# A change to a kernel

A Trainium2 kernel in raw Bass. Each change is traced through the code before it is run; then its result is given, and at the end why.

## The inputs

From the reference program:

~~~python
kernel_name = 'mk_xattn_seq_d1_seqx_r4_088bf2'
_drawn_inputs = setup_inputs
def setup_inputs(seed: int=0):
    np.random.seed(seed)
    _w = jnp.asarray
    def _rec_inputs():
        import jax
        import jax.numpy as jnp
        _rk = jax.random.key(seed)
        x = -0.000719 + 1.001 * jax.random.normal(jax.random.fold_in(_rk, 1), (8, 112, 320), jnp.float32)
        _lenS = 112 - jax.random.randint(jax.random.fold_in(_rk, 7), (8,), 0, max(1, 112 // 4) + 1, jnp.int32)
        _lenS2 = 375 - jax.random.randint(jax.random.fold_in(_rk, 8), (8,), 0, max(1, 375 // 4) + 1, jnp.int32)
        _ctx_2048P = jax.random.normal(jax.random.fold_in(_rk, 11), (8, 16, 512), jnp.float32)
        _ctx_2048c = jax.random.dirichlet(jax.random.fold_in(_rk, 511), 0.3 * jnp.ones((16,), jnp.float32), (8, 375))
        _ctx_2048t = jnp.einsum('bsk,bkd->bsd', _ctx_2048c, _ctx_2048P)
        _ctx_2048t = _ctx_2048t * jax.lax.rsqrt(jnp.mean(jnp.square(_ctx_2048t)) + 1e-12) * 0.953939
        ctx_2048 = 0.00257118 + 0.99863 * (_ctx_2048t + 0.3 * jax.random.normal(jax.random.fold_in(_rk, 611), (8, 375, 512), jnp.float32))
        fside_S_0 = jax.random.uniform(jax.random.fold_in(_rk, 12), (112,), jnp.float32, 0.0, 0.999706)
        return (x, ctx_2048, fside_S_0)
    x, ctx_2048, fside_S_0 = _rec_inputs()
    def _L0_xattn_setup():
        import jax, jax.numpy as jnp
        import numpy as np
        HEADS = 20
        NUM_TOKENS = 4
        IP_SCALE = 1.0
        SEM_SCALE = 0.5
        RESCALE = 1.0
        EPS = 1e-12
        def _l2norm(x, axis=-1):
            n = jnp.sqrt(jnp.sum(x * x, axis=axis, keepdims=True))
            return x / jnp.maximum(n, EPS)
        key = jax.random.key(seed)
        ks = jax.random.split(key, 10)
        B, S, C = (2, 256, 320)
        T, E = (81, 512)
        inp = {'hidden_states': jax.random.normal(ks[0], (B, S, C), jnp.float32), 'encoder_hidden_states': jax.random.normal(ks[1], (B, T, E), jnp.float32), 'spatial_mask': jax.random.uniform(ks[2], (S,), jnp.float32), 'W_q': jax.random.normal(ks[3], (C, C), jnp.float32) * C ** (-0.5), 'W_k': jax.random.normal(ks[4], (E, C), jnp.float32) * E ** (-0.5), 'W_v': jax.random.normal(ks[5], (E, C), jnp.float32) * E ** (-0.5), 'W_k_ip': jax.random.normal(ks[6], (E, C), jnp.float32) * E ** (-0.5), 'W_v_ip': jax.random.normal(ks[7], (E, C), jnp.float32) * E ** (-0.5), 'W_out': jax.random.normal(ks[8], (C, C), jnp.float32) * C ** (-0.5), 'b_out': jnp.zeros((C,), jnp.float32)}
        return inp
    _L0_xattn_all = _L0_xattn_setup()
    _L0_xattn_in = {k: v for k, v in _L0_xattn_all.items() if k in ('W_q', 'W_k', 'W_v', 'W_k_ip', 'W_v_ip', 'W_out', 'b_out')}
    del _L0_xattn_all
    return {'x': x, 'ctx_2048': ctx_2048, 'fside_S_0': fside_S_0, 'L0_xattn_W_q': _L0_xattn_in['W_q'], 'L0_xattn_W_k': _L0_xattn_in['W_k'], 'L0_xattn_W_v': _L0_xattn_in['W_v'], 'L0_xattn_W_k_ip': _L0_xattn_in['W_k_ip'], 'L0_xattn_W_v_ip': _L0_xattn_in['W_v_ip'], 'L0_xattn_W_out': _L0_xattn_in['W_out'], 'L0_xattn_b_out': _L0_xattn_in['b_out']}
def setup_inputs(seed=0):
    import zlib
    import numpy as np
    out = dict(_drawn_inputs(seed))
    spreads = {'L0_xattn_b_out': (0.0, 0.1)}
    factors = {}
    for name, (base, spread) in spreads.items():
        noise = np.random.default_rng([zlib.crc32(name.encode()), seed]).standard_normal(out[name].shape)
        drawn = base * np.exp(spread * noise) if base else spread * noise
        out[name] = jnp.asarray(drawn.astype(out[name].dtype))
    for name, factor in factors.items():
        out[name] = (out[name] * factor).astype(out[name].dtype)
    return out
~~~

## The kernel

This version passes the check below. Parts that the changes do not touch are left out, as marked.

~~~python
import numpy as np
import concourse.bass as bass
from concourse import mybir
from contextlib import ExitStack
B, S, C, E = 8, 112, 320, 512
NTOK, NIP = 375, 4
T = NTOK - NIP
H, D = 20, 16
NG = 5
TP = 384
KW = T + 1
KH = KW // 2
KT = 2 * TP
IP0 = KW
EPS = 1e-12
NP = NTOK + 1
MV = 22
ROWS = (128, 128, T - 256)
CW = (128, 128, 64)
GOFF = (0, 384, 640)
STACK = ((0, 3), (1, 2), (2, 1))
FILLS = 16
MT, MT0 = 7, 2
REST = 10
KQ = (len(STACK) + 6) * 16
def spread(core, *others):
    keyed = []
    for w, units in enumerate((core,) + others):
        keyed += [((k + 0.5) / len(units), w, u) for k, u in enumerate(units)]
    return [u for _, _, u in sorted(keyed, key=lambda t: (t[0], t[1]))]
def master_schedule():
    def split(b):
        return [("E", b, 0), ("El", b, 0), ("E", b, 1), ("El", b, 1)]
    qs = [("q", c, n) for n in range(2) for c in range(3)]
# ... lines 35 to 39 left out
    for b in range(B):
        last = b + 1 == B
# ... lines 42 to 67 left out
        for r in range(NG):
            g = NG * b + r
            mm, maxes = maxes[:counts[r]], maxes[counts[r]:]
            st = [("St", g + 1, c) for c in range(3)] if g + 1 < NG * B else []
            core = st[0:2] + [("gram", g, 0)] + st[2:3] + [("gram", g, 1), ("gram", g, 2)]
            core += [("pv", g - 1)] if g else []
            if r == NG - 1 and not last:
                core = core[2:3] + core[0:1] + core[4:5] + core[1:2] + core[5:6] + core[3:4] + core[6:]
            units = spread(core, side[r], mm)
            if r == 3 and not last:
                units = units[:MT if b else MT0] + [("mT", n)] + units[MT if b else MT0:]
# ... lines 79 to 87 left out
RING = ("K", "G", "V", "T", "pT", "cT", "o", "max", "mT")
NR = 3
PRO = ("q", "kip", "vip", "qip")
def heads(b, i):
    return slice(0, H) if b < B - 1 else (slice(0, 12), slice(12, H))[i]
def build(nc, xT, xr, ctxT, mask, wq, wk, wv, wkip, wvip, wout, bout, ident_d, hm_q, hm_v, krow, out):
    f32, bf16 = mybir.dt.float32, mybir.dt.bfloat16
    ALU = mybir.AluOpType
    ACT = mybir.ActivationFunctionType
    AX = mybir.AxisListType
    order = master_schedule()
    seq = {u: n for n, u in enumerate([u for u in order if u[0] in RING])}
    posp = {u: n for n, u in enumerate([u for u in order if u[0] in PRO])}
    kd = nc.dram_tensor("kd", [2, 3, C, TP], bf16, kind="Internal").ap()
    qd = nc.dram_tensor("qd", [2, 3, 4, C, S], bf16, kind="Internal").ap()
    vd = nc.dram_tensor("vd", [B, NIP, C], f32, kind="Internal").ap()
    ctx = ExitStack()
    with ctx:
        def sb(name, shape, dt=f32):
            return ctx.enter_context(nc.sbuf_tensor(name, shape, dt))
        def sem(name):
            return ctx.enter_context(nc.semaphore(name))
        f32r = mybir.dt.float32r
        qst = [sb(f"qst{i}", [99, H, S], bf16) for i in range(3)]
        kst = [sb(f"kst{i}", [99, H, TP], bf16) for i in range(3)]
        et = sb("et", [128, 4, NP])
        eh = [sb(f"eh{i}", [128, 4, NP], f32r) for i in range(2)]
        el = [sb(f"el{i}", [128, 4, NP], f32r) for i in range(2)]
# ... lines 116 to 119 left out
        wvl = sb("wvl", [128, 4, C], f32r)
        wq_s = sb("wq_s", [128, 3, C])
        wo_s = sb("wo_s", [128, 3, C])
        Gh = [sb(f"Gh{i}", [128, 768], bf16) for i in range(2)]
        Gl = [sb(f"Gl{i}", [128, 768], bf16) for i in range(2)]
        Vt = [sb(f"Vt{i}", [128, 3, H, MV]) for i in range(2)]
        big = sb("big", [128, 6 * 3 * 448])
        ks = sb("ks", [128, 3, KT + KH + TP - KW], bf16)
        qs2 = sb("qs2", [128, 3, 448], bf16)
        kr = sb("kr", [128, KT + KH])
        ET_IP = sb("ET_IP", [128, 4, B * NIP])
        kipT = sb("kipT", [128, 3, B * NIP])
        vip = sb("vip", [B * NIP, C])
        Sip = sb("Sip", [S, B, H * NIP])
        sq = sb("sq", [128, 4, B * NIP])
        nip = sb("nip", [S, B * NIP])
        vr = [sb(f"vr{i}", [H * NIP, C]) for i in range(2)]
        xs = [sb(f"xs{i}", [S, C]) for i in range(2)]
        bias = sb("bias", [S, C])
        mask_s = sb("mask_s", [S, 1])
        ident = sb("ident", [128, 128])
        ones = sb("ones", [128, S])
        hq = sb("hq", [128, 3, H])
        hv = sb("hv", [H * NIP, C])
# ... lines 144 to 147 left out
        OT = [sb(f"OT{i}", [128, NG, S]) for i in range(2)]
        R = sb("R", [S, H, 32])
# ... lines 150 to 160 left out
        res = [sb(f"res{i}", [S, C]) for i in range(2)]
        ksf = ks[:, :, :].rearrange("p j n -> p (j n)")
        qs = [ksf[:, 1344 * i:1344 * i + 1344].rearrange("p (j n) -> p j n", j=3) for i in range(2)] + [qs2[:, :, :]]
        eb = [big[:, 1344 * i:1344 * (i + 1)] for i in range(3)]
        wb = [big[:, 1344 * (i + 3):1344 * (i + 4)] for i in range(3)]
        xT_s = big[:, 0:3 * 896].rearrange("p (c n) -> p c n", c=3)
        kblk = big[:, 0:1920].rearrange("p (c b k) -> p c b k", c=3, b=B)
        qT = big[:, 5248:5248 + 2688].rearrange("p (c n) -> p c n", c=3)
        wkip_s = big[:, 2688:2688 + 1280].rearrange("p (c n) -> p c n", c=4)
        wvip_s = big[:, 3968:3968 + 1280].rearrange("p (c n) -> p c n", c=4)
        wk_s = Vt[0][:, :, :, :].rearrange("p a b c -> p (a b c)")[:, 0:4 * C].rearrange("p (c n) -> p c n", c=4)
        wv_s = Vt[1][:, :, :, :].rearrange("p a b c -> p (a b c)")[:, 0:4 * C].rearrange("p (c n) -> p c n", c=4)
        P = [ctx.enter_context(nc.psum_tensor(f"P{i}", [128, 512], f32)) for i in range(2)]
        Y = [ctx.enter_context(nc.psum_tensor(f"Y{i}", [128, 512], f32)) for i in range(2)]
        O = ctx.enter_context(nc.psum_tensor("O", [128, 512], f32))
        PR = [ctx.enter_context(nc.psum_tensor(f"PR{i}", [128, 512], f32)) for i in range(NR)]
# ... lines 177 to 189 left out
        s_pa = sem("s_pa")
        s_kb = sem("s_kb")
        s_sq = sem("s_sq")
        s_nq = sem("s_nq")
# ... lines 194 to 196 left out
        s_kr = [sem(f"s_kr{i}") for i in range(3)]
        s_vw = sem("s_vw")
        s_vr = [sem(f"s_vr{i}") for i in range(2)]
        s_vb = sem("s_vb")
        s_xr = [sem(f"s_xr{i}") for i in range(2)]
# ... lines 202 to 209 left out
        s_mr = [sem(f"s_mr{i}") for i in range(2)]
        s_st = sem("s_st")
        s_exp = sem("s_exp")
        s_2e = sem("s_2e")
        s_wr = sem("s_wr")
        s_gram = sem("s_gram")
        s_P = sem("s_P")
        s_S = sem("s_S")
        s_o = sem("s_o")
        s_pv = sem("s_pv")
        s_ot = sem("s_ot")
# ... lines 221 to 228 left out
        s_xb = sem("s_xb")
# ... lines 230 to 233 left out
        def transposed(b, n):
            cut = 3 if b == B - 1 else 4
            return (0, cut) if n == 0 else (cut, NG)
        def filled(eng, u):
            eng.wait_ge(s_ring, seq[u] + 1)
        def freed(eng, n):
            eng.wait_ge(s_free[n % NR], n // NR + 1)
        block = ctx.enter_context(nc.Block())
        def written(b):
            return 64 * b
        def q_written(eng, slots=2):
            for n in range(slots):
                eng.wait_ge(s_qw[n], 16 * 2)
        @block.sync
        def _(sp):
            def load_q(b):
                o = 0
                for i, n in STACK:
                    for _ in range(n):
                        sp.dma_start(qst[b % 3][o:o + D, :, :].rearrange("d h s -> d (h s)"),
                                     qd[b // 4, i, b % 4].rearrange("(d h) s -> d (h s)", d=D)).then_inc(s_kr[b % 3], 16)
                        o += D
            def load_k(b):
                o = 0
                for i, n in STACK:
                    sp.dma_start(kst[b % 3][o:o + D * n, :, :].rearrange("d h t -> d (h t)"),
                                 kd[b % 2, 0:n].rearrange("j (d h) t -> (j d) (h t)", d=D)).then_inc(s_kr[b % 3], 16)
                    o += D * n
            def load_e(b):
                if b < B:
                    filled(sp, ("K", b - 1, 2))
                    sp.dma_start(et[:, :, :], ctxT[b]).then_inc(s_et, 16)
# ... lines 266 to 275 left out
                    for c in range(4)]
            ip += [(wkip_s, wkip.rearrange("(c p) n -> p c n", p=128)), (hq[:, :, :], hm_q),
                     (wvip_s, wvip.rearrange("(c p) n -> p c n", p=128))]
            rest = [(kst[i][96:99, :, :], krow.rearrange("r (h t) -> r h t", h=H)) for i in range(3)]
            rest += [(ident[:, :], ident_d), (hv[:, :], hm_v), (mask_s[:, :], mask), (bias[:, :], bout.partition_broadcast(S))]
            rest += [(wo_s[0:CW[c], c, :], wout[128 * c:128 * c + CW[c], :]) for c in range(3)]
            assert len(rest) == REST
            for u in order:
                if u[0] == "q":
                    c, n, w, k = u[1], u[2], CW[u[1]], posp[u] % 3
                    if posp[u] == 5:
                        load_e(1)
                    sp.wait_ge(s_spl, posp[u] + 1)
                    sp.dma_start(qd[n, :, :, 128 * c:128 * c + w, :].rearrange("j b p s -> p (j b) s"),
                                 qs[k][0:w, :, :].rearrange("p j (b s) -> p (j b) s", b=4)).then_inc(s_qw[k], 16)
                    if posp[u] < 2:
                        for dst, src in (ip[:4], ip[4:])[posp[u]]:
                            sp.dma_start(dst, src).then_inc(s_wi, 16)
                    else:
                        now, rest = rest[:3], rest[3:]
                        for dst, src in now:
                            sp.dma_start(dst, src).then_inc(s_w, 16)
                if u == ("vip",):
                    sp.wait_ge(s_pa, posp[u] + 1)
                    sp.dma_start(vd.rearrange("b n c -> (b n) c"), vip[:, :]).then_inc(s_vw, 16)
                if u[0] == "K" and u[2] == 2:
                    b = u[1]
                    if b:
                        load_e(b + 1)
                    sp.wait_ge(s_spl, 6 + b + 1)
                    if b >= 2:
                        sp.wait_ge(s_kr[(b - 2) % 3], KQ * ((b - 2) // 3 + 1))
                    for c in range(2):
                        sp.dma_start(kd[b % 2, :, 128 * c:128 * c + 128, :].rearrange("j p t -> p j t"),
                                     ks[:, :, TP * c:TP * c + TP]).then_inc(s_kw, 16)
                    for i, n in enumerate((KH, TP - KH)):
                        sp.dma_start(kd[b % 2, :, 256:C, KH * i:KH * i + n].rearrange("j p t -> p j t"),
                                     ks[64 * i:64 * i + 64, :, KT:KT + n]).then_inc(s_kw, 16)
                if u[0] == "Kr":
                    b = u[1]
                    sp.wait_ge(s_kw, written(b + 1))
                    if b >= 3:
                        sp.wait_ge(s_st, 3 * NG * (b - 2))
                        filled(sp, ("max", b - 3, H - 1))
                    load_k(b)
                    if b == 0:
                        load_q(1)
                        load_q(2)
# ... lines 324 to 331 left out
                if u[0] == "St" and u[1] % NG == 1 and u[2] == 0 and 1 <= u[1] // NG < B - 2:
                    b = u[1] // NG + 2
                    sp.wait_ge(s_st, 3 * NG * (b - 2))
                    filled(sp, ("max", b - 3, H - 1))
                    load_q(b)
                if u[0] == "St" and u[1] % NG == 0 and u[2] == 0:
                    b = u[1] // NG
                    if b == 0:
                        sp.wait_ge(s_vw, 16)
                    if b >= 2:
                        filled(sp, ("cT", b - 2))
                    sp.dma_start(vr[b % 2][:, :], vd[b].unsqueeze(0).broadcast_to([H, NIP, C])).then_inc(s_vr[b % 2], 16)
                    if b >= 2:
                        sp.wait_ge(s_fin, b - 1)
                    sp.dma_start(xs[b % 2][:, :], xr[b]).then_inc(s_xr[b % 2], 16)
                if u[0] == "o":
                    b = u[1]
                    sp.wait_ge(s_fin, b + 1)
                    sp.dma_start(out[b], res[b % 2][:, :]).then_inc(s_out[b % 2], 16)
            for i in range(2):
                sp.wait_ge(s_out[i], 16 * (B // 2))
        @block.gpsimd
        def _(pool):
            fills = [0]
            def fill(region, value):
                pool.memset(region, value).then_inc(s_set, 1)
                fills[0] += 1
                pool.wait_ge(s_set, fills[0])
            for i in range(2):
                fill(Gh[i][:, :].bitcast(f32), 0.0)
# ... lines 362 to 373 left out
            for u in order:
# ... lines 375 to 377 left out
                if u[0] == "K" and u[2] == 2:
                    b = u[1]
                    pool.wait_ge(s_kres, 3 * b + 3)
                    if b:
                        pool.wait_ge(s_kw, written(b))
                    else:
                        q_written(pool)
                        pool.memset(ks[:, 0, 0:KT].rearrange("p (c t) -> p c t", c=2)[:, :, KW:TP], 0.0).then_inc(s_pad, 1)
                        pool.memset(ks[:, :, KT + KH:KT + KH + TP - KW], 0.0).then_inc(s_pad, 1)
                        pool.memset(kr[:, 0:KT].rearrange("p (c t) -> p c t", c=2)[:, :, KW:TP], 0.0).then_inc(s_pad, 1)
                        pool.wait_ge(s_pad, 3)
                    for j in range(2):
                        r, n = kr[:, 0:KT + KH], KT + KH
                        if j == 0:
                            pool.tensor_scalar(ks[:, 1, 0:n], r, 1.0, 0.0, ALU.mult, ALU.add).then_inc(s_km, 1)
                        else:
                            pool.tensor_tensor(ks[:, 2, 0:n], r, ks[:, 1, 0:n], ALU.subtract).then_inc(s_spl, 1)
                        if j == 0:
                            pool.wait_ge(s_km, b + 1)
                if u[0] == "St":
                    g, c = u[1], u[2]
                    pool.wait_ge(s_2e, 3 * g + c + 1)
                    hi = eb[g % 3].bitcast(bf16)[:, 896 * c + 1:896 * c + 896:2]
                    w = wb[g % 3][:, 448 * c:448 * c + 448]
                    pool.tensor_tensor(w, w, hi, ALU.subtract).then_inc(s_wr, 1)
                if u[0] == "pw":
                    b, i = u[1], u[2]
                    hs = heads(b, i)
                    pool.wait_ge(s_clamp, b + i + 1)
                    pool.tensor_tensor(nrm[:, hs], ssq[:, hs], half[:, hs], ALU.pow).then_inc(s_pw, 1)
        @block.scalar
        def _(act):
            for u in order:
                k = u[0]
                bank = PR[seq[u] % NR] if k in RING else None
                if u == ("w", 0):
                    act.wait_ge(s_wk, 16)
                    act.activation(wk2[:, :, :], wk_s[:, :, 256:C], ACT.Copy)
                    act.activation(wkh[:, :, :], wk_s[:, :, 0:256], ACT.Copy).then_inc(s_wh, 1)
                elif u == ("w", 1):
                    act.wait_ge(s_wr_, 16)
                    act.activation(wvh[:, :, :], wv_s, ACT.Copy).then_inc(s_wh, 1)
                elif k == "E":
                    b, sl = u[1], slice(2 * u[2], 2 * u[2] + 2)
                    act.wait_ge(s_et, 16 * (b + 1))
                    if b >= 2:
                        filled(act, ("V", b - 2, 2))
                    act.activation(eh[b % 2][:, sl, :], et[:, sl, :], ACT.Copy).then_inc(s_eh, 1)
                elif k in PRO:
                    act.wait_ge(s_pp, posp[u] + 1)
                    src = pro[posp[u] % 4]
                    if k == "q":
                        c, n = u[1], u[2]
                        act.activation(qT[0:CW[c], c, 448 * n:448 * n + 448], src[0:CW[c], 0:448], ACT.Copy,
                                       scale=D ** -0.5).then_inc(s_pa, 1)
                    elif k == "kip":
                        act.activation(kipT[0:CW[u[1]], u[1], :], src[0:CW[u[1]], 0:32], ACT.Copy).then_inc(s_pa, 1)
                    elif k == "vip":
                        act.activation(vip[:, :], src[0:32, 0:C], ACT.Copy).then_inc(s_pa, 1)
                    else:
                        act.activation(Sip[:, u[1], :], src[0:S, 0:80], ACT.Copy).then_inc(s_pa, 1)
                elif k == "K":
                    b, c, w = u[1], u[2], (KW, KW, KH)[u[2]]
# ... lines 441 to 443 left out
                    else:
                        q_written(act)
                    act.activation(ks[:, 0, TP * c:TP * c + w], bank[:, 0:w], ACT.Copy).then_inc(s_kh, 1)
                elif k == "G":
                    b, i, r = u[1], u[2], ROWS[u[2]]
# ... lines 449 to 461 left out
                    act.activation(Vt[b % 2][0:r, i, :, 16:20],
                                   bank[0:r, IP0 - 128 * i:NP - 128 * i].unsqueeze(1).broadcast_to([r, H, NIP]),
                                   ACT.Copy).then_inc(s_gh, 1)
                elif k == "V":
                    b, i, r = u[1], u[2], ROWS[u[2]]
                    filled(act, u)
                    if b >= 2:
                        act.wait_ge(s_pv, NG * (b - 1))
                    act.activation(Vt[b % 2][0:r, i, :, 0:D], bank[0:r, 0:C].rearrange("p (h d) -> p h d", d=D),
                                   ACT.Copy).then_inc(s_free[seq[u] % NR], 1)
                elif k == "St":
                    g, c = u[1], u[2]
# ... lines 474 to 476 left out
                    e = eb[g % 3][:, 448 * c:448 * c + 448]
                    act.activation(e, P[(3 * g + c) % 2][:, 0:448], ACT.Exp).then_inc(s_exp, 1)
                    act.wait_ge(s_exp, 3 * g + c + 1)
                    act.activation(wb[g % 3][:, 448 * c:448 * c + 448], e, ACT.Copy, scale=2.0).then_inc(s_2e, 1)
                elif k == "pv":
                    g = u[1]
                    b, r = divmod(g, NG)
# ... lines 484 to 486 left out
                    sl = (g % 4) * S
                    act.activation(OT[b % 2][:, r, :], O[:, sl:sl + S], ACT.Copy).then_inc(s_ot, 1)
                elif k == "T":
                    b, n = u[1], u[2]
# ... lines 491 to 494 left out
                    act.activation(R[:, 4 * lo:4 * hi, :], bank[0:S, 0:128 * (hi - lo)].rearrange("p (h d) -> p h d", d=32),
                                   ACT.Copy).then_inc(s_free[seq[u] % NR], 1)
                elif k == "z":
                    hs = heads(u[1], u[2])
# ... lines 499 to 508 left out
        def _(dve):
            chain = [0]
            def link(ins):
                chain[0] += 1
                ins.then_inc(s_d, 1)
                dve.wait_ge(s_d, chain[0])
            dve.memset(O[:, :], 0.0).then_inc(s_o, 1)
            for u in order:
# ... lines 517 to 552 left out
                elif k == "K":
# ... lines 554 to 557 left out
                    dve.tensor_tensor(kr[:, TP * c:TP * c + w], bank[:, 0:w], ks[:, 0, TP * c:TP * c + w],
                                      ALU.subtract).then_inc(s_kres, 1)
                    dve.wait_ge(s_kres, 3 * b + c + 1)
                    dve.sem_inc(s_free[seq[u] % NR], 1)
                elif k == "G":
# ... lines 563 to 567 left out
                    a = min(128, T - 128 * i)
                    rest = T - 128 * i - a
                    o = GOFF[i]
                    low = dve.tensor_tensor(gl[0:r, o:o + a], bank[0:r, 0:a], gh[0:r, o:o + a], ALU.subtract)
                    if rest:
                        low = dve.scalar_tensor_tensor(gl[0:r, o + a:o + a + rest], bank[0:r, a:a + rest], 2.0,
                                                       gh[0:r, o + a:o + a + rest], ALU.mult, ALU.subtract)
                    low.then_inc(s_free[seq[u] % NR], 1)
                elif k == "max":
                    b, h = u[1], u[2]
                    if b == 0 and h == 0:
                        dve.wait_ge(s_w, 16 * REST)
                    filled(dve, u)
                    dve.tensor_reduce(mx[b % 2][:, h:h + 1], bank[0:S, 0:T], AX.X, ALU.max).then_inc(s_free[seq[u] % NR], 1)
                elif k == "mT":
                    b = u[1]
# ... lines 584 to 587 left out
                    link(dve.tensor_scalar(ma[:, 0, :], p, -1.0, None, ALU.mult))
                    dve.scalar_tensor_tensor(mr[:, :], p, -1.0, ma[:, 0, :], ALU.mult, ALU.subtract).then_inc(s_free[seq[u] % NR], 1)
                    freed(dve, seq[u])
                    link(dve.tensor_copy(ma[:, 1, :], mr[:, :]))
                    dve.tensor_tensor(ma[:, 2, :], mr[:, :], ma[:, 1, :], ALU.subtract).then_inc(s_ms, 1)
                elif k == "gram":
                    g, j = u[1], u[2]
                    y = 3 * g + j
                    w = [wb[g % 3][:, 448 * c:448 * c + 448] for c in range(3)]
                    dve.wait_ge(s_gram, y + 1)
                    dve.wait_ge(s_wr, y + 1)
                    dve.tensor_tensor(w[j], w[j], Y[y % 2][:, 0:448], ALU.mult).then_inc(s_P, 1)
                    if j:
                        dve.wait_ge(s_P, y + 1)
                    if j == 1:
                        dve.tensor_tensor(w[0], w[0], w[1], ALU.add).then_inc(s_S, 1)
                    if j == 2:
                        dve.wait_ge(s_S, 2 * g + 1)
                        dve.tensor_tensor(w[0], w[0], w[2], ALU.add).then_inc(s_S, 1)
                elif k == "T":
                    b, n = u[1], u[2]
                    if n == 0:
                        dve.wait_ge(s_vr[b % 2], 16 * (b // 2 + 1))
                        dve.tensor_tensor(vr[b % 2][:, :], vr[b % 2][:, :], hv[:, :], ALU.mult).then_inc(s_vb, 1)
                        if b < B - 1:
                            continue
                    freed(dve, seq[u])
                    if b == 0:
                        dve.wait_ge(s_nq, 3)
                        link(dve.tensor_scalar(nip[:, :], nip[:, :], EPS, None, ALU.max))
                        link(dve.reciprocal(nip[:, :], nip[:, :]))
                    hs = heads(b, n)
                    dve.tensor_scalar(ssq[:, hs], R[:, hs, 21], 0.0, None, ALU.max).then_inc(s_clamp, 1)
                elif k in ("r", "p"):
# ... lines 622 to 646 left out
                    else:
                        link(dve.scalar_tensor_tensor(zz, zz, 0.5, Sip[:, b, :].rearrange("p (h n) -> p h n", n=NIP)[:, hs, :],
                                                      ALU.mult, ALU.add))
                        link(dve.tensor_reduce(zx, zz, AX.X, ALU.max))
                        dve.tensor_tensor(zz, zz, zb, ALU.subtract).then_inc(s_z, 1)
                elif k == "cT":
                    b = u[1]
                    dve.wait_ge(s_xr[b % 2], 16 * (b // 2 + 1))
                    if b >= 2:
                        dve.wait_ge(s_out[b % 2], 16 * (b // 2))
                    dve.tensor_tensor(res[b % 2][:, :], xs[b % 2][:, :], bias[:, :], ALU.add).then_inc(s_xb, 1)
                elif k == "o":
                    b = u[1]
                    filled(dve, u)
                    dve.wait_ge(s_xb, b + 1)
                    rr = res[b % 2][:, :]
                    dve.tensor_tensor(rr, bank[0:S, 0:C], rr, ALU.add).then_inc(s_free[seq[u] % NR], 1)
                    freed(dve, seq[u])
                    dve.sem_inc(s_fin, 1)
                elif k == "qip" and u[1] == 0:
                    dve.wait_ge(s_nq, 1)
                    dve.wait_ge(s_set, FILLS)
                    dve.tensor_copy(nip[:, :], O[0:S, 0:32]).then_inc(s_nq, 1)
        @block.tensor
        def _(pe):
            def mm(o, st, mv, start, stop, **kw):
                return pe.matmul(o, st, mv, start=start, stop=stop, **kw)
            for u in order:
# ... lines 675 to 751 left out
                elif k == "max":
                    b, h = u[1], u[2]
                    if b == 0 and h == 0:
                        pe.wait_ge(s_w, 16 * REST)
                    if h == 0:
                        pe.wait_ge(s_kr[b % 3], KQ * (b // 3 + 1))
                    mm(bank[0:S, 0:T], qst[b % 3][0:96, h, :], kst[b % 3][0:96, h, 0:T], True, True).then_inc(s_ring, 1)
                elif k == "mT":
                    b = u[1]
                    freed(pe, seq[("max", b, H - 1)])
                    pe.transpose(bank[0:H, 0:S], mx[b % 2][:, :], ident[0:S, 0:S]).then_inc(s_ring, 1)
                elif k == "St":
# ... lines 764 to 766 left out
                    if n == 0:
                        pe.wait_ge(s_set, FILLS)
                        pe.wait_ge(s_pa, len(posp))
                    if n >= 2:
                        pe.wait_ge(s_exp, n - 1)
                    if r == 0 and c == 0:
                        pe.wait_ge(s_mr[b % 2], 48 * (b // 2 + 1))
                    for j in range(4):
                        h = 4 * r + j
                        last = mm(P[n % 2][:, S * j:S * j + S], kst[b % 3][:, h, 128 * c:128 * c + 128],
                                  qst[b % 3][:, h, :], True, True)
                    last.then_inc(s_st, 1)
                elif k == "gram":
                    g, j = u[1], u[2]
                    b, r = divmod(g, NG)
                    y = 3 * g + j
                    if y >= 2:
                        pe.wait_ge(s_P, y - 1)
                    if j == 0 and r == 0:
                        freed(pe, seq[("G", b, 2)])
                    pe.wait_ge(s_exp, y + 1)
                    hi = eb[g % 3].bitcast(bf16)
                    d = Y[y % 2][:, 0:448]
                    for i in range(j + 1):
                        o = GOFF[i] + 128 * (j - i)
                        mv = hi[:, 896 * i + 1:896 * i + 896:2]
                        mm(d, Gh[b % 2][:, o:o + 128], mv, i == 0, False)
                        last = mm(d, Gl[b % 2][:, o:o + 128], mv, False, i == j)
                    last.then_inc(s_gram, 1)
                elif k == "pv":
                    g = u[1]
                    b, r = divmod(g, NG)
                    if g == 0:
                        pe.wait_ge(s_nq, 3)
                    if r == 0:
                        freed(pe, seq[("V", b, 2)])
                    if g:
                        pe.wait_ge(s_ot, g)
                    sl = (g % 4) * S
                    for c in range(3):
                        for j in range(4):
                            mm(O[32 * j:32 * j + MV, sl:sl + S], Vt[b % 2][:, c, 4 * r + j, :],
                               eb[g % 3][:, 448 * c + S * j:448 * c + S * j + S], c == 0, False)
                    pe.wait_ge(s_S, 2 * g + 2)
                    for j in range(4):
                        last = mm(O[32 * j:32 * j + MV, sl:sl + S], usel[:, :],
                                  wb[g % 3][:, S * j:S * j + S], False, True)
                    last.then_inc(s_pv, 1)
                elif k == "T":
                    b, n = u[1], u[2]
                    lo, hi = transposed(b, n)
                    pe.wait_ge(s_ot, NG * b + hi)
                    for r in range(lo, hi):
                        last = pe.transpose(bank[0:S, 128 * (r - lo):128 * (r - lo) + 128], OT[b % 2][:, r, :], ident[:, :])
                    last.then_inc(s_ring, 1)
                elif k == "pT":
                    b = u[1]
                    pe.wait_ge(s_p, b + (2 if b == B - 1 else 1))
                    pe.transpose(bank[0:80, 0:S], pe_[:, :, :].rearrange("p h n -> p (h n)"), ident[0:S, 0:S]).then_inc(s_ring, 1)
                elif k == "cT":
                    b = u[1]
                    pe.wait_ge(s_vb, b + 1)
                    freed(pe, seq[("pT", b)])
                    t = tn[:, :, :].rearrange("p h d -> p (h d)")
# ... lines 831 to 841 left out
def kernel(x, ctx_2048, fside_S_0, L0_xattn_W_q, L0_xattn_W_k, L0_xattn_W_v, L0_xattn_W_k_ip, L0_xattn_W_v_ip,
# ... lines 843 to 856 left out
    krow = np.zeros((3, H, TP), ml_dtypes.bfloat16)
# ... lines 858 to 876 left out
    args = {n: nc.dram_tensor(n, a.shape, mybir.dt.from_np(a.dtype), kind="ExternalInput").ap() for n, a in arrays.items()}
    out = nc.dram_tensor("out", (B, S, C), mybir.dt.float32, kind="ExternalOutput").ap()
# ... lines 879 to 882 left out
~~~

## The check

Each version is built for the chip and then run in the instruction-level simulator with its race detector on. The run must end, and the outputs must be finite and agree with the reference within bounds. A version can fail by a data race, a semaphore race, a deadlock, NaN or inf, wrong values, a read of memory that it has not written, or a refusal by the build. The simulator fills memory that was never written with NaN and refuses most reads of bytes that still belong to an earlier tile.

## Change 1, to the kernel above

~~~diff
--- before.py
+++ after.py
@@ -21,8 +21,10 @@
 STACK = ((0, 3), (1, 2), (2, 1))
 FILLS = 16
 MT, MT0 = 7, 2
-REST = 10
+REST = 9
 KQ = (len(STACK) + 6) * 16
+def kq(b):
+    return KQ * (b // 3 + 1) + (16 if b % 3 == 2 else 0)
 def spread(core, *others):
     keyed = []
     for w, units in enumerate((core,) + others):
@@ -69,10 +71,11 @@
             g = NG * b + r
             mm, maxes = maxes[:counts[r]], maxes[counts[r]:]
             st = [("St", g + 1, c) for c in range(3)] if g + 1 < NG * B else []
-            core = st[0:2] + [("gram", g, 0)] + st[2:3] + [("gram", g, 1), ("gram", g, 2)]
-            core += [("pv", g - 1)] if g else []
+            us = [("pv", g - 1)] if g else []
+            core = st[0:2] + [("gram", g, 2)] + us + st[2:3] + [("gram", g, 1), ("ev", g, 2), ("ev", g, 1), ("gram", g, 0), ("ev", g, 0)]
             if r == NG - 1 and not last:
-                core = core[2:3] + core[0:1] + core[4:5] + core[1:2] + core[5:6] + core[3:4] + core[6:]
+                core = [("gram", g, 2)] + us + st[0:1] + [("gram", g, 1), ("ev", g, 2), ("ev", g, 1)] + st[1:2]
+                core += [("gram", g, 0), ("ev", g, 0)] + st[2:3]
             units = spread(core, side[r], mm)
             if r == 3 and not last:
                 units = units[:MT if b else MT0] + [("mT", n)] + units[MT if b else MT0:]
@@ -109,7 +112,7 @@
             return ctx.enter_context(nc.semaphore(name))
         f32r = mybir.dt.float32r
         qst = [sb(f"qst{i}", [99, H, S], bf16) for i in range(3)]
-        kst = [sb(f"kst{i}", [99, H, TP], bf16) for i in range(3)]
+        kst = [sb(f"kst{i}", [(99, 99, 128)[i], H, TP], bf16) for i in range(3)]
         et = sb("et", [128, 4, NP])
         eh = [sb(f"eh{i}", [128, 4, NP], f32r) for i in range(2)]
         el = [sb(f"el{i}", [128, 4, NP], f32r) for i in range(2)]
@@ -120,21 +123,20 @@
         wvl = sb("wvl", [128, 4, C], f32r)
         wq_s = sb("wq_s", [128, 3, C])
         wo_s = sb("wo_s", [128, 3, C])
-        Gh = [sb(f"Gh{i}", [128, 768], bf16) for i in range(2)]
-        Gl = [sb(f"Gl{i}", [128, 768], bf16) for i in range(2)]
+        Gh = [sb(f"Gh{i}", [128, 768], f32r) for i in range(2)]
+        Gl = [sb(f"Gl{i}", [128, 768], f32r) for i in range(2)]
         Vt = [sb(f"Vt{i}", [128, 3, H, MV]) for i in range(2)]
-        big = sb("big", [128, 6 * 3 * 448])
+        big = sb("big", [128, 3 * 1344])
+        er = [sb(f"er{i}", [128, 1344], f32r) for i in range(2)]
         ks = sb("ks", [128, 3, KT + KH + TP - KW], bf16)
         qs2 = sb("qs2", [128, 3, 448], bf16)
         kr = sb("kr", [128, KT + KH])
         ET_IP = sb("ET_IP", [128, 4, B * NIP])
         kipT = sb("kipT", [128, 3, B * NIP])
-        vip = sb("vip", [B * NIP, C])
         Sip = sb("Sip", [S, B, H * NIP])
         sq = sb("sq", [128, 4, B * NIP])
         nip = sb("nip", [S, B * NIP])
-        vr = [sb(f"vr{i}", [H * NIP, C]) for i in range(2)]
-        xs = [sb(f"xs{i}", [S, C]) for i in range(2)]
+        vx = sb("vx", [128, 4 * C])
         bias = sb("bias", [S, C])
         mask_s = sb("mask_s", [S, 1])
         ident = sb("ident", [128, 128])
@@ -162,12 +164,14 @@
         ksf = ks[:, :, :].rearrange("p j n -> p (j n)")
         qs = [ksf[:, 1344 * i:1344 * i + 1344].rearrange("p (j n) -> p j n", j=3) for i in range(2)] + [qs2[:, :, :]]
         eb = [big[:, 1344 * i:1344 * (i + 1)] for i in range(3)]
-        wb = [big[:, 1344 * (i + 3):1344 * (i + 4)] for i in range(3)]
+        vr = [vx[0:H * NIP, C * i:C * i + C] for i in range(2)]
+        xs = [vx[0:S, C * (i + 2):C * (i + 2) + C] for i in range(2)]
+        vip = res[1][0:B * NIP, :]
         xT_s = big[:, 0:3 * 896].rearrange("p (c n) -> p c n", c=3)
         kblk = big[:, 0:1920].rearrange("p (c b k) -> p c b k", c=3, b=B)
-        qT = big[:, 5248:5248 + 2688].rearrange("p (c n) -> p c n", c=3)
+        qT = kst[2][:, :, :].rearrange("p h t -> p (h t)").bitcast(f32)[:, 0:2688].rearrange("p (c n) -> p c n", c=3)
         wkip_s = big[:, 2688:2688 + 1280].rearrange("p (c n) -> p c n", c=4)
-        wvip_s = big[:, 3968:3968 + 1280].rearrange("p (c n) -> p c n", c=4)
+        wvip_s = vx[:, :].rearrange("p (c n) -> p c n", c=4)
         wk_s = Vt[0][:, :, :, :].rearrange("p a b c -> p (a b c)")[:, 0:4 * C].rearrange("p (c n) -> p c n", c=4)
         wv_s = Vt[1][:, :, :, :].rearrange("p a b c -> p (a b c)")[:, 0:4 * C].rearrange("p (c n) -> p c n", c=4)
         P = [ctx.enter_context(nc.psum_tensor(f"P{i}", [128, 512], f32)) for i in range(2)]
@@ -210,8 +214,8 @@
         s_mr = [sem(f"s_mr{i}") for i in range(2)]
         s_st = sem("s_st")
         s_exp = sem("s_exp")
-        s_2e = sem("s_2e")
-        s_wr = sem("s_wr")
+        s_er = sem("s_er")
+        s_ev = sem("s_ev")
         s_gram = sem("s_gram")
         s_P = sem("s_P")
         s_S = sem("s_S")
@@ -276,7 +280,7 @@
                     for c in range(4)]
             ip += [(wkip_s, wkip.rearrange("(c p) n -> p c n", p=128)), (hq[:, :, :], hm_q),
                      (wvip_s, wvip.rearrange("(c p) n -> p c n", p=128))]
-            rest = [(kst[i][96:99, :, :], krow.rearrange("r (h t) -> r h t", h=H)) for i in range(3)]
+            rest = [(kst[i][96:99, :, :], krow.rearrange("r (h t) -> r h t", h=H)) for i in range(2)]
             rest += [(ident[:, :], ident_d), (hv[:, :], hm_v), (mask_s[:, :], mask), (bias[:, :], bout.partition_broadcast(S))]
             rest += [(wo_s[0:CW[c], c, :], wout[128 * c:128 * c + CW[c], :]) for c in range(3)]
             assert len(rest) == REST
@@ -297,14 +301,14 @@
                             sp.dma_start(dst, src).then_inc(s_w, 16)
                 if u == ("vip",):
                     sp.wait_ge(s_pa, posp[u] + 1)
-                    sp.dma_start(vd.rearrange("b n c -> (b n) c"), vip[:, :]).then_inc(s_vw, 16)
+                    sp.dma_start(vd.rearrange("b n c -> (b n) c"), vip).then_inc(s_vw, 16)
                 if u[0] == "K" and u[2] == 2:
                     b = u[1]
                     if b:
                         load_e(b + 1)
                     sp.wait_ge(s_spl, 6 + b + 1)
                     if b >= 2:
-                        sp.wait_ge(s_kr[(b - 2) % 3], KQ * ((b - 2) // 3 + 1))
+                        sp.wait_ge(s_kr[(b - 2) % 3], kq(b - 2))
                     for c in range(2):
                         sp.dma_start(kd[b % 2, :, 128 * c:128 * c + 128, :].rearrange("j p t -> p j t"),
                                      ks[:, :, TP * c:TP * c + TP]).then_inc(s_kw, 16)
@@ -317,6 +321,9 @@
                     if b >= 3:
                         sp.wait_ge(s_st, 3 * NG * (b - 2))
                         filled(sp, ("max", b - 3, H - 1))
+                    if b == 2:
+                        sp.wait_ge(s_pa, len(posp))
+                        sp.dma_start(kst[2][96:99, :, :], krow.rearrange("r (h t) -> r h t", h=H)).then_inc(s_kr[2], 16)
                     load_k(b)
                     if b == 0:
                         load_q(1)
@@ -340,10 +347,10 @@
                         sp.wait_ge(s_vw, 16)
                     if b >= 2:
                         filled(sp, ("cT", b - 2))
-                    sp.dma_start(vr[b % 2][:, :], vd[b].unsqueeze(0).broadcast_to([H, NIP, C])).then_inc(s_vr[b % 2], 16)
+                    sp.dma_start(vr[b % 2], vd[b].unsqueeze(0).broadcast_to([H, NIP, C])).then_inc(s_vr[b % 2], 16)
                     if b >= 2:
                         sp.wait_ge(s_fin, b - 1)
-                    sp.dma_start(xs[b % 2][:, :], xr[b]).then_inc(s_xr[b % 2], 16)
+                    sp.dma_start(xs[b % 2], xr[b]).then_inc(s_xr[b % 2], 16)
                 if u[0] == "o":
                     b = u[1]
                     sp.wait_ge(s_fin, b + 1)
@@ -394,12 +401,13 @@
                             pool.tensor_tensor(ks[:, 2, 0:n], r, ks[:, 1, 0:n], ALU.subtract).then_inc(s_spl, 1)
                         if j == 0:
                             pool.wait_ge(s_km, b + 1)
-                if u[0] == "St":
-                    g, c = u[1], u[2]
-                    pool.wait_ge(s_2e, 3 * g + c + 1)
-                    hi = eb[g % 3].bitcast(bf16)[:, 896 * c + 1:896 * c + 896:2]
-                    w = wb[g % 3][:, 448 * c:448 * c + 448]
-                    pool.tensor_tensor(w, w, hi, ALU.subtract).then_inc(s_wr, 1)
+                if u[0] == "ev" and u[2] < 2:
+                    g, j = u[1], u[2]
+                    p = [eb[g % 3][:, 448 * c:448 * c + 448] for c in range(3)]
+                    pool.wait_ge(s_P, 3 * g + 3 - j)
+                    if j == 0:
+                        pool.wait_ge(s_S, 2 * g + 1)
+                    pool.tensor_tensor(p[j], p[j], p[j + 1], ALU.add).then_inc(s_S, 1)
                 if u[0] == "pw":
                     b, i = u[1], u[2]
                     hs = heads(b, i)
@@ -433,7 +441,7 @@
                     elif k == "kip":
                         act.activation(kipT[0:CW[u[1]], u[1], :], src[0:CW[u[1]], 0:32], ACT.Copy).then_inc(s_pa, 1)
                     elif k == "vip":
-                        act.activation(vip[:, :], src[0:32, 0:C], ACT.Copy).then_inc(s_pa, 1)
+                        act.activation(vip, src[0:32, 0:C], ACT.Copy).then_inc(s_pa, 1)
                     else:
                         act.activation(Sip[:, u[1], :], src[0:S, 0:80], ACT.Copy).then_inc(s_pa, 1)
                 elif k == "K":
@@ -477,7 +485,9 @@
                     e = eb[g % 3][:, 448 * c:448 * c + 448]
                     act.activation(e, P[(3 * g + c) % 2][:, 0:448], ACT.Exp).then_inc(s_exp, 1)
                     act.wait_ge(s_exp, 3 * g + c + 1)
-                    act.activation(wb[g % 3][:, 448 * c:448 * c + 448], e, ACT.Copy, scale=2.0).then_inc(s_2e, 1)
+                    if g >= 2:
+                        act.wait_ge(s_gram, 3 * (g - 1))
+                    act.activation(er[g % 2][:, 448 * c:448 * c + 448], e, ACT.Copy).then_inc(s_er, 1)
                 elif k == "pv":
                     g = u[1]
                     b, r = divmod(g, NG)
@@ -568,10 +578,10 @@
                     a = min(128, T - 128 * i)
                     rest = T - 128 * i - a
                     o = GOFF[i]
-                    low = dve.tensor_tensor(gl[0:r, o:o + a], bank[0:r, 0:a], gh[0:r, o:o + a], ALU.subtract)
+                    low = dve.tensor_tensor(gl[0:r, o:o + a], bank[0:r, 0:a], gh[0:r, o:o + a].bitcast(f32), ALU.subtract)
                     if rest:
                         low = dve.scalar_tensor_tensor(gl[0:r, o + a:o + a + rest], bank[0:r, a:a + rest], 2.0,
-                                                       gh[0:r, o + a:o + a + rest], ALU.mult, ALU.subtract)
+                                                       gh[0:r, o + a:o + a + rest].bitcast(f32), ALU.mult, ALU.subtract)
                     low.then_inc(s_free[seq[u] % NR], 1)
                 elif k == "max":
                     b, h = u[1], u[2]
@@ -590,25 +600,18 @@
                     freed(dve, seq[u])
                     link(dve.tensor_copy(ma[:, 1, :], mr[:, :]))
                     dve.tensor_tensor(ma[:, 2, :], mr[:, :], ma[:, 1, :], ALU.subtract).then_inc(s_ms, 1)
-                elif k == "gram":
+                elif k == "ev":
                     g, j = u[1], u[2]
-                    y = 3 * g + j
-                    w = [wb[g % 3][:, 448 * c:448 * c + 448] for c in range(3)]
+                    y = 3 * g + 2 - j
+                    e = eb[g % 3][:, 448 * j:448 * j + 448]
                     dve.wait_ge(s_gram, y + 1)
-                    dve.wait_ge(s_wr, y + 1)
-                    dve.tensor_tensor(w[j], w[j], Y[y % 2][:, 0:448], ALU.mult).then_inc(s_P, 1)
-                    if j:
-                        dve.wait_ge(s_P, y + 1)
-                    if j == 1:
-                        dve.tensor_tensor(w[0], w[0], w[1], ALU.add).then_inc(s_S, 1)
-                    if j == 2:
-                        dve.wait_ge(s_S, 2 * g + 1)
-                        dve.tensor_tensor(w[0], w[0], w[2], ALU.add).then_inc(s_S, 1)
+                    dve.wait_ge(s_ev, y + 1)
+                    dve.tensor_tensor(e, e, Y[y % 2][:, 0:448], ALU.mult).then_inc(s_P, 1)
                 elif k == "T":
                     b, n = u[1], u[2]
                     if n == 0:
                         dve.wait_ge(s_vr[b % 2], 16 * (b // 2 + 1))
-                        dve.tensor_tensor(vr[b % 2][:, :], vr[b % 2][:, :], hv[:, :], ALU.mult).then_inc(s_vb, 1)
+                        dve.tensor_tensor(vr[b % 2], vr[b % 2], hv[:, :], ALU.mult).then_inc(s_vb, 1)
                         if b < B - 1:
                             continue
                     freed(dve, seq[u])
@@ -652,9 +655,11 @@
                 elif k == "cT":
                     b = u[1]
                     dve.wait_ge(s_xr[b % 2], 16 * (b // 2 + 1))
+                    if b == 1:
+                        dve.wait_ge(s_vw, 16)
                     if b >= 2:
                         dve.wait_ge(s_out[b % 2], 16 * (b // 2))
-                    dve.tensor_tensor(res[b % 2][:, :], xs[b % 2][:, :], bias[:, :], ALU.add).then_inc(s_xb, 1)
+                    dve.tensor_tensor(res[b % 2][:, :], xs[b % 2], bias[:, :], ALU.add).then_inc(s_xb, 1)
                 elif k == "o":
                     b = u[1]
                     filled(dve, u)
@@ -754,7 +759,7 @@
                     if b == 0 and h == 0:
                         pe.wait_ge(s_w, 16 * REST)
                     if h == 0:
-                        pe.wait_ge(s_kr[b % 3], KQ * (b // 3 + 1))
+                        pe.wait_ge(s_kr[b % 3], kq(b))
                     mm(bank[0:S, 0:T], qst[b % 3][0:96, h, :], kst[b % 3][0:96, h, 0:T], True, True).then_inc(s_ring, 1)
                 elif k == "mT":
                     b = u[1]
@@ -773,44 +778,48 @@
                         pe.wait_ge(s_mr[b % 2], 48 * (b // 2 + 1))
                     for j in range(4):
                         h = 4 * r + j
-                        last = mm(P[n % 2][:, S * j:S * j + S], kst[b % 3][:, h, 128 * c:128 * c + 128],
+                        last = mm(P[n % 2][:, S * j:S * j + S], kst[b % 3][0:99, h, 128 * c:128 * c + 128],
                                   qst[b % 3][:, h, :], True, True)
                     last.then_inc(s_st, 1)
                 elif k == "gram":
                     g, j = u[1], u[2]
                     b, r = divmod(g, NG)
-                    y = 3 * g + j
+                    y = 3 * g + 2 - j
                     if y >= 2:
                         pe.wait_ge(s_P, y - 1)
-                    if j == 0 and r == 0:
+                    if j == 2 and r == 0:
                         freed(pe, seq[("G", b, 2)])
-                    pe.wait_ge(s_exp, y + 1)
-                    hi = eb[g % 3].bitcast(bf16)
+                    if j == 2:
+                        pe.wait_ge(s_er, 3 * g + 3)
                     d = Y[y % 2][:, 0:448]
                     for i in range(j + 1):
                         o = GOFF[i] + 128 * (j - i)
-                        mv = hi[:, 896 * i + 1:896 * i + 896:2]
+                        mv = er[g % 2][:, 448 * i:448 * i + 448]
                         mm(d, Gh[b % 2][:, o:o + 128], mv, i == 0, False)
                         last = mm(d, Gl[b % 2][:, o:o + 128], mv, False, i == j)
                     last.then_inc(s_gram, 1)
+                elif k == "ev":
+                    g, c = u[1], u[2]
+                    b, r = divmod(g, NG)
+                    if c == 2:
+                        if g == 0:
+                            pe.wait_ge(s_nq, 3)
+                        if r == 0:
+                            freed(pe, seq[("V", b, 2)])
+                        if g:
+                            pe.wait_ge(s_ot, g)
+                    sl = (g % 4) * S
+                    for j in range(4):
+                        last = mm(O[32 * j:32 * j + MV, sl:sl + S], Vt[b % 2][:, c, 4 * r + j, :],
+                                  eb[g % 3][:, 448 * c + S * j:448 * c + S * j + S], c == 2, False)
+                    last.then_inc(s_ev, 1)
                 elif k == "pv":
                     g = u[1]
-                    b, r = divmod(g, NG)
-                    if g == 0:
-                        pe.wait_ge(s_nq, 3)
-                    if r == 0:
-                        freed(pe, seq[("V", b, 2)])
-                    if g:
-                        pe.wait_ge(s_ot, g)
                     sl = (g % 4) * S
-                    for c in range(3):
-                        for j in range(4):
-                            mm(O[32 * j:32 * j + MV, sl:sl + S], Vt[b % 2][:, c, 4 * r + j, :],
-                               eb[g % 3][:, 448 * c + S * j:448 * c + S * j + S], c == 0, False)
                     pe.wait_ge(s_S, 2 * g + 2)
                     for j in range(4):
                         last = mm(O[32 * j:32 * j + MV, sl:sl + S], usel[:, :],
-                                  wb[g % 3][:, S * j:S * j + S], False, True)
+                                  eb[g % 3][:, S * j:S * j + S], False, True)
                     last.then_inc(s_pv, 1)
                 elif k == "T":
                     b, n = u[1], u[2]
~~~

### Trace

1. The diff, in order.
- `REST` becomes 9; `kq(b)` adds 16 to the target when `b % 3 == 2`.
- The round order changes: gram chunks run 2, 1, 0; `ev` units are new; `pv(g-1)` moves earlier.
- `kst[2]` grows to 128 partitions. `Gh`/`Gl` become f32r. `big` halves. `er` is new.
- `vr`, `xs`, `wvip_s` move into `vx`; `vip` into `res[1]`; `qT` into `kst[2]`.
- `s_2e`/`s_wr` give way to `s_er`/`s_ev`.
- Sync loads `krow` for `kst[2]` at `Kr` 2.
- Pool loses the `2e-hi` work and gains the two sums. Act copies to `er`. DVE multiplies `eb` in place. `cT` 1 gains a wait on `s_vw`. PE splits the value product from `pv`.

2. Space per partition. `Gh`/`Gl` add 4\*768\*2 = 6144 bytes; `big` loses 16128; `er` adds 2\*1344\*4 = 10752; `vip` loses 1280; `vx` replaces four 1280-byte tiles exactly. Net is -512 bytes. `kst[2]` keeps 15360 bytes per partition.

3. Aliases in `big`: 4032 words. `xT_s` ends at 2688 and `wkip_s` at 3968, both inside. Every St matmul follows `pe.wait_ge(s_pa, len(posp))`, so exp writes into `eb` follow all prologue matmuls. In bounds and ordered.

4. `qT`: 7680 bf16 bitcast is 3840 words, and 2688 are used. Can `load_k(2)` or the krow DMA overwrite it early? Before both, `sp.wait_ge(s_pa, len(posp))` means Act has drained the last prologue bank, so the PE reads are finished. The splits of `qT` were waited on as `s_spl >= posp + 1` before each q store. `rest` no longer touches `kst[2]`. Ordered.

5. Counts. `rest` is 2+4+3 = 9 and drains at `posp` 2, 3, 4. `KQ` is 9\*16 = 144. `s_kr[2]` for b=2 gets 6 q loads, 3 k loads and 1 krow: 160 = `kq(2)`. For b=5 the target is 288+16 = 304, matching. Can b=5 loads fill the wait for 160? `load_q(5)` and `load_k(5)` follow `filled(sp, ("max", 2, H-1))`, and PE passed `kq(2)` before those maxes. So 160 was complete. No mixed meeting.

6. `vip` in `res[1]`: Act writes it and the vd DMA reads it. The first later writer is DVE at `cT` 1, behind `dve.wait_ge(s_vw, 16)`. `wvip_s` in `vx`: the first overwrite is `vr[0]` at St(0), behind `sp.wait_ge(s_vw, 16)`, which follows vip and thus its matmul. `xs` and the b=1 loads come later on the same instruction stream. The slices of `vx` are disjoint: 0, 320, 640, 960. `res` is created before `vip` is named.

7. Counters for grams. y = 3g+2-j, so chunks 2, 1, 0 give 3g, 3g+1, 3g+2. g=0: gram2 writes Y[0] and gram1 writes Y[1] without need of `s_P`; gram0 has y=2 and waits `s_P >= 1`. That increment is DVE's `ev` 2, which needs `s_gram >= 1` and `s_ev >= 1`; PE issues ev2 before gram0 in both core orders. g=20: gram2 waits `s_P >= 59`, from g=19. g=39: gram0 waits 118, given by its own ev2. `St` is empty in the last round and the order still stands. Y banks are drained before reuse and no cycle appears.

8. In-place product. DVE overwrites chunk j of `eb[g % 3]` after `s_ev >= y+1`, when PE finished reading it, and `s_gram`, which follows `s_er >= 3g+3` and so the Act copies. Pool at ev1 waits `s_P >= 3g+2`, sums chunks 1 and 2, then at ev0 waits `s_P >= 3g+3` and `s_S >= 2g+1`. `pv` waits `s_S >= 2g+2` and reads chunk 0. All readers and writers are chained. Pool operands are f32 in SBUF, so no PSUM access arises.

9. Removed waits. PE lost `s_exp >= y+1`; `s_er` covers it since Act waits on `s_exp` before copying. `er[g % 2]` reuse waits `s_gram >= 3*(g-1)`: for g=2 that is 3, all grams of g=0. St(g+1) in round g needs `s_gram` 3g, issued in earlier rounds. The reuse wait of `eb` lies in left-out lines; `s_pv` still covers every reader, since `pv` is the last.

10. Accumulation in `O`. Does a `start` clear an open partial sum? The Trainium skill's PSUM page says `first_mm` clears the bits of the whole bank in the written quadrants. ev2(g) has `start` for quadrants 0 to 3. `pv(g-1)` precedes it in both core orders, `spread` preserves core order, and PE additionally waits `s_ot >= g`. From ev2(g) to `pv(g)` no printed unit other than ev1(g) and ev0(g) writes `O`, and neither has a `start`, so the later products add correctly. The Act read of `O` and the PE writes never overlap.

11. Values. Y is (Gh+Gl) times `er`, upper triangle with doubled off-diagonal blocks, and is multiplied by `e`. Summed over chunks this is the quadratic form; `er` loses only f32r rounding. Chunk 2 has 115 real rows; rows above meet the zero-filled `Gh`. The fill bitcasts to f32 and covers all 768 columns. Both matmul operands are f32r. Whether the builder objects to an f32 zero fill under an f32r operand, the Trainium skill does not say.

12. Schedule. `ev(5b, 2)` waits `freed(V(b, 2))` one round earlier than `pv(5b)` once did. If V(b, 2) sat in round 0 of batch b after it, PE would hang. Likewise `mT` sits at unit 7 of a longer list, and must follow the last max. The `side` and `counts` lines are left out; neither question can be closed from the printed text. G(b) must already be filled before round 5b, and Act's wait for V(b) is met from the previous batch's first round, so an earlier place is available.

13. Weighing. Every printed semaphore count balances and no printed access lacks an order. The riskiest new access is the in-place DVE write of `eb`, closed by `dve.wait_ge(s_ev, y + 1)`. The remainder of doubt is a hang through left-out placements, or a refusal over f32r. The forecast is a pass.

Verdict before the run: it passes the check (chance of passing: 77 in 100).

### Result

The version passed the check. It also gave the right result on a Trainium2 chip.

## Why change 1 passed

A near version failed with a data race:

~~~text
PsumBankConflict: PSUM bank conflict (core 0): Activation READ(O) and the earlier PE WRITE(O) both use PSUM bank 4, partitions 0-31, and nothing orders them: the earlier instruction is PE instruction #346 and engine Activation is only synchronized with PE instructions through #345.
Prior Instruction I-3742 :  PE Matmult out=[dt.float32@O_set+112:[[512, 22], [1, 112]]] in=[dt.float32@big_set+2240:[[4032, 128], [1, 112]], dt.float32@Vt0_set+968:[[1320, 128], [1, 22]]] start_tensor_calc=True stop_tensor_calc=False tile_size=(128, 32) tile_position=(0, 0) 
[cut]
~~~

From that version to this one:

~~~diff
--- before.py
+++ after.py
@@ -73,7 +73,7 @@
             st = [("St", g + 1, c) for c in range(3)] if g + 1 < NG * B else []
             us = [("pv", g - 1)] if g else []
-            core = st[0:2] + [("gram", g, 2)] + us + [("ev", g, 2)] + st[2:3] + [("gram", g, 1), ("ev", g, 1), ("gram", g, 0), ("ev", g, 0)]
+            core = st[0:2] + [("gram", g, 2)] + us + st[2:3] + [("gram", g, 1), ("ev", g, 2), ("ev", g, 1), ("gram", g, 0), ("ev", g, 0)]
             if r == NG - 1 and not last:
-                core = [("gram", g, 2)] + st[0:1] + us + [("ev", g, 2), ("gram", g, 1), ("ev", g, 1)] + st[1:2]
+                core = [("gram", g, 2)] + us + st[0:1] + [("gram", g, 1), ("ev", g, 2), ("ev", g, 1)] + st[1:2]
                 core += [("gram", g, 0), ("ev", g, 0)] + st[2:3]
             units = spread(core, side[r], mm)
@@ -402,5 +402,5 @@
                         if j == 0:
                             pool.wait_ge(s_km, b + 1)
-                if u[0] == "gram" and u[2] < 2:
+                if u[0] == "ev" and u[2] < 2:
                     g, j = u[1], u[2]
                     p = [eb[g % 3][:, 448 * c:448 * c + 448] for c in range(3)]
@@ -601,5 +601,5 @@
                     link(dve.tensor_copy(ma[:, 1, :], mr[:, :]))
                     dve.tensor_tensor(ma[:, 2, :], mr[:, :], ma[:, 1, :], ALU.subtract).then_inc(s_ms, 1)
-                elif k == "gram":
+                elif k == "ev":
                     g, j = u[1], u[2]
                     y = 3 * g + 2 - j
@@ -807,6 +807,6 @@
                         if r == 0:
                             freed(pe, seq[("V", b, 2)])
-                        if g >= 4:
-                            pe.wait_ge(s_ot, g - 3)
+                        if g:
+                            pe.wait_ge(s_ot, g)
                     sl = (g % 4) * S
                     for j in range(4):
~~~

All four `sl` slices lie in the single bank of `O`, so different columns give no protection. The easiest place to break is `("ev", g, 2)`: it now opens group g in `O`, while Activation copies `pv` g-1 out as `OT`. The lines `if g:` and `pe.wait_ge(s_ot, g)` hold PE until that copy has completed. `us` precedes `("ev", g, 2)` in both core orders, so the `start` cannot clear an open group g-1 either.

The near version waited only `if g >= 4:` for `g - 3`, which guards reuse of the same columns. Its message fits. `O_set+112` is slice 1, `big_set+2240` is `eb[1]` at offset 896 (c = 2, j = 0), and `Vt0_set+968` is 2\*440 + 4\*22 (chunk 2, head 4). The write is thus the first matmul of `("ev", 1, 2)`. The read is likely the copy for `pv` 0, synchronized only through #345.

The deciding rule is in the message and the Trainium skill's PSUM page: two engines may not touch one bank and quadrant together, disjoint columns included. The other hunks reorder units or move the Pool and DVE branches from `gram` units to `ev` units, and do not remove this pair.

The trace in hindsight. The forecast was right. Step 10 decided it: it cites `s_ot >= g` and ends with "The Act read of `O` and the PE writes never overlap". It argued mainly from the clearing of bits and did not say that other columns of the bank also conflict. Step 13 ranked the in-place `eb` write as riskiest, whereas the near version broke at `O`.

Step 12 says "`mT` sits at unit 7"; that is `MT`, for b >= 1, while b = 0 uses `MT0 = 2`. The recounted space (-512 bytes), 160 and 304 for `kq`, and 59 and 118 for `s_P` hold.

Steps 9 and 12 rest partly on left-out lines. The result settles their doubts, and the f32r fill of step 11, for this version.

To carry over. When a change opens the next accumulation group in a PSUM bank before the previous result's copy was formerly known to be done, check that PE waits for the other engine's last read of that bank in any quadrant that PE writes, whatever the columns, not merely for reuse of the same columns.
